# A change to a kernel

A Trainium2 kernel in Tile. Each change is traced through the code before it is run; then its result is given, and at the end why.

## The inputs

From the reference program:

~~~python
kernel_name = 'mk_gnn_resnorm_d1_gnn_r8_304728'
_drawn_inputs = setup_inputs
def setup_inputs(seed: int=0):
    np.random.seed(seed)
    _w = jnp.asarray
    def _rec_inputs():
        import jax
        import jax.numpy as jnp
        _gk = jax.random.key(seed)
        x = -0.000202 + 1 * jax.random.normal(jax.random.fold_in(_gk, 1), (12500, 64), jnp.float32)
        src = jax.random.randint(jax.random.fold_in(_gk, 2), (400000,), 0, 12500, jnp.int32)
        dst = jax.random.randint(jax.random.fold_in(_gk, 3), (400000,), 0, 12500, jnp.int32)
        _o = jnp.argsort(dst, stable=True)
        src = src[_o]
        dst = dst[_o]
        edge_attr_16 = 0.000196303 + 1.00016 * jax.random.normal(jax.random.fold_in(_gk, 11), (400000, 16), jnp.float32)
        return (x, src, dst, edge_attr_16)
    x, src, dst, edge_attr_16 = _rec_inputs()
    def _L0_gnn_setup():
        import jax, jax.numpy as jnp
        import numpy as np
        N_NODES = 12500
        N_EDGES = 200000
        HIDDEN = 64
        EDGE_DIM = 16
        key = jax.random.key(seed)
        ks = jax.random.split(key, 9)
        x = jax.random.normal(ks[0], (N_NODES, HIDDEN), dtype=jnp.float32)
        edge_index = jax.random.randint(ks[1], (2, N_EDGES), 0, N_NODES, dtype=jnp.int32)
        edge_attr = jax.random.normal(ks[2], (N_EDGES, EDGE_DIM), dtype=jnp.float32)
        s1 = 1.0 / np.sqrt(HIDDEN * 2 + EDGE_DIM)
        s2 = 1.0 / np.sqrt(HIDDEN)
        s3 = 1.0 / np.sqrt(HIDDEN * 2)
        W1 = jax.random.uniform(ks[3], (HIDDEN * 2 + EDGE_DIM, HIDDEN), jnp.float32, -s1, s1)
        b1 = jax.random.uniform(ks[4], (HIDDEN,), jnp.float32, -s1, s1)
        W2 = jax.random.uniform(ks[5], (HIDDEN, HIDDEN), jnp.float32, -s2, s2)
        b2 = jax.random.uniform(ks[6], (HIDDEN,), jnp.float32, -s2, s2)
        W3 = jax.random.uniform(ks[7], (HIDDEN * 2, HIDDEN), jnp.float32, -s3, s3)
        b3 = jax.random.uniform(ks[8], (HIDDEN,), jnp.float32, -s3, s3)
        return {'x': x, 'edge_index': edge_index, 'edge_attr': edge_attr, 'W1': W1, 'b1': b1, 'W2': W2, 'b2': b2, 'W3': W3, 'b3': b3}
    _L0_gnn_all = _L0_gnn_setup()
    _L0_gnn_in = {k: v for k, v in _L0_gnn_all.items() if k in ('W1', 'b1', 'W2', 'b2', 'W3', 'b3')}
    del _L0_gnn_all
    return {'x': x, 'src': src, 'dst': dst, 'edge_attr_16': edge_attr_16, 'L0_gnn_W1': _L0_gnn_in['W1'], 'L0_gnn_b1': _L0_gnn_in['b1'], 'L0_gnn_W2': _L0_gnn_in['W2'], 'L0_gnn_b2': _L0_gnn_in['b2'], 'L0_gnn_W3': _L0_gnn_in['W3'], 'L0_gnn_b3': _L0_gnn_in['b3']}
def setup_inputs(seed=0):
    import zlib
    import numpy as np
    out = dict(_drawn_inputs(seed))
    spreads = {}
    factors = {}
    for name, (base, spread) in spreads.items():
        noise = np.random.default_rng([zlib.crc32(name.encode()), seed]).standard_normal(out[name].shape)
        drawn = base * np.exp(spread * noise) if base else spread * noise
        out[name] = jnp.asarray(drawn.astype(out[name].dtype))
    for name, factor in factors.items():
        out[name] = (out[name] * factor).astype(out[name].dtype)
    return out
~~~

## The kernel

This version passes the check below.

~~~python
from contextlib import ExitStack
import concourse.bass as bass
import concourse.tile as tile
from concourse import mybir
from concourse.bass import ds
from concourse.masks import make_identity
from concourse._compat import with_exitstack
F32 = mybir.dt.float32
BF16 = mybir.dt.bfloat16
I32 = mybir.dt.int32
AF = mybir.ActivationFunctionType
OP = mybir.AluOpType
AX = mybir.AxisListType
PSUM = bass.MemoryType.PSUM
DRAM = bass.MemoryType.DRAM
ENG = mybir.EngineType
P = 128
G = 4
CT = 24
OT = 8
W = 112
AHEAD = 3
RAW = 14
TABLES = 4
SPAN = 6
ACOL = 27
VCOL = 16
LAG = CT * P // 32
U = 125
NACC = 4
GAHEAD = 2
@with_exitstack
def kernel_body(
    ctx: ExitStack,
    tc: tile.TileContext,
    x: bass.AP,
    xt: bass.AP,
    src_c: bass.AP,
    src_row: bass.AP,
    dst_c: bass.AP,
    dst_row: bass.AP,
    attr_t: bass.AP,
    base: bass.AP,
    w1: bass.AP,
    b1: bass.AP,
    w2: bass.AP,
    b2: bass.AP,
    w3: bass.AP,
    b3: bass.AP,
    out: bass.AP,
    edges: int,
):
    nc = tc.nc
    N, D = x.shape
    const = ctx.enter_context(tc.tile_pool(name="const", bufs=1))
    dram = ctx.enter_context(tc.tile_pool(name="dram", bufs=1, space=DRAM))
    pa = dram.tile([N, D], F32, name="pa")
    badi = const.tile([1, 1], I32, name="badi")
    ident = const.tile([P, P], F32, name="ident")
    make_identity(nc, ident)
    with ExitStack() as inner:
        windows(inner, tc, ident, badi, pa, x, xt, src_c, src_row, dst_c, dst_row, attr_t, base, w1, b1, w2, b2, w3, b3, out, edges)
    flag = nc.values_load(badi[0:1, 0:1], min_val=0, max_val=2 * P,
                          skip_runtime_bounds_check_because="a count of partitions")
    with tc.If(flag > 0):
        general(tc, ident, x, xt, src_c, dst_c, dst_row, attr_t, w1, b1, w2, b2, w3, b3, out, edges)
def windows(ctx, tc, ident, badi, pa, x, xt, src_c, src_row, dst_c, dst_row, attr_t, base, w1, b1, w2, b2, w3, b3, out, edges):
    nc = tc.nc
    N, D = x.shape
    NP = xt.shape[1]
    A = attr_t.shape[0]
    TILES = edges // P
    NCH = base.shape[1]
    assert W + A == P and N + W <= NP
    const = ctx.enter_context(tc.tile_pool(name="fconst", bufs=1))
    fast = ctx.enter_context(tc.tile_pool(name="fast", bufs=1))
    sc = fast.tile([P, TILES], I32, name="sc")
    nc.sync.dma_start(sc[:, :CT], src_c[:, :CT])
    bi = fast.tile([1, NCH], I32, name="bi")
    nc.sync.dma_start(bi, base)
    dc = fast.tile([P, TILES], I32, name="dc")
    nc.sync.dma_start(dc[:, :CT], dst_c[:, :CT])
    w1ab = const.tile([D, 2, D], F32, name="w1ab")
    nc.sync.dma_start(w1ab, w1[0:2 * D, :].rearrange("(s k) m -> k s m", k=D))
    w1d = const.tile([P, P], F32, name="w1d")
    nc.vector.memset(w1d, 0.0)
    b1s = const.tile([P, 1], F32, name="b1s")
    w2d = const.tile([P, P], F32, name="w2d")
    nc.vector.memset(w2d, 0.0)
    w3s = const.tile([P, D], F32, name="w3s")
    for s in range(2):
        h = slice(s * D, (s + 1) * D)
        nc.scalar.dma_start(w1d[h, h], w1[0:D, :])
        nc.scalar.dma_start(b1s[h, :], b1.rearrange("(k o) -> k o", o=1))
        nc.scalar.dma_start(w2d[h, h], w2)
        nc.scalar.dma_start(w3s[h, :], w3[D:2 * D, :])
    w3x = const.tile([D, D], F32, name="w3x")
    nc.scalar.dma_start(w3x, w3[0:D, :])
    b3r = const.tile([1, G, D], F32, name="b3r")
    nc.scalar.dma_start(b3r, b3.rearrange("(o i k) -> o i k", o=1, i=1).to_broadcast([1, G, D]))
    left = const.tile([1, D], F32, name="left")
    nc.scalar.dma_start(left, b2.rearrange("(o k) -> o k", o=1))
    b2p = const.tile([3, D], BF16, name="b2p")
    for s in range(3):
        part = const.tile([1, D], BF16, name=f"part{s}")
        nc.vector.tensor_copy(part, left)
        if s < 2:
            nc.vector.tensor_tensor(left, left, part, op=OP.subtract)
        nc.scalar.dma_start(b2p[s:s + 1, :], part)
    b2r = const.tile([3, OT, D], BF16, name="b2r")
    nc.vector.tensor_copy(b2r, b2p[:, None, :].to_broadcast([3, OT, D]))
    one3 = const.tile([3, P], BF16, name="one3")
    nc.vector.memset(one3, 1.0)
    ones = const.tile([1, P], F32, name="ones")
    nc.vector.memset(ones, 1.0)
    onec = const.tile([P, 1], F32, name="onec")
    nc.vector.memset(onec, 1.0)
    zero = const.tile([P, 1], F32, name="zero")
    nc.vector.memset(zero, 0.0)
    pre = ctx.enter_context(tc.tile_pool(name="pre", bufs=1))
    mis = ctx.enter_context(tc.tile_pool(name="mis", bufs=2, space=PSUM))
    XC = 2048
    xs = fast.tile([P, NP], F32, name="xs")
    def resident(s, c):
        w = min(XC, NP - c)
        nc.sync.dma_start(xs[s * D:(s + 1) * D, c:c + w], xt[:, c:c + w])
    def table(c):
        n = min(4 * P, N - c)
        if c % XC == 0:
            resident(0, c)
        ps = mis.tile([P, 4, D], F32, name="mm")
        k = (n + P - 1) // P
        for i in range(k):
            o = c + i * P
            nc.tensor.matmul(ps[:, i, :], xs[0:D, o:o + P], w1ab[:, 0, :], start=True, stop=True)
        t = pre.tile([P, 4, D], F32, name="t")
        nc.vector.tensor_copy(t[:, :k], ps[:, :k])
        f = n // P
        if f:
            nc.scalar.dma_start(pa[c:c + f * P, :].rearrange("(i p) d -> p i d", p=P), t[:, :f])
        if n % P:
            nc.scalar.dma_start(pa[c + f * P:c + n, :], t[:n % P, f, :])
    agg = fast.tile([P, NP], F32, name="agg")
    bf = fast.tile([1, NCH], F32, name="bf")
    nc.vector.tensor_copy(bf, bi)
    rowi = fast.tile([P, W], I32, name="rowi")
    nc.gpsimd.iota(rowi, pattern=[[1, W]], base=0, channel_multiplier=0)
    row = fast.tile([P, W], F32, name="row")
    nc.vector.tensor_copy(row, rowi)
    coli = fast.tile([P, 1], I32, name="coli")
    nc.gpsimd.iota(coli, pattern=[[0, 1]], base=0, channel_multiplier=1)
    colf = fast.tile([P, 1], F32, name="colf")
    nc.vector.tensor_copy(colf, coli)
    wb = fast.tile([P, NCH], F32, name="wb")
    wps = ctx.enter_context(tc.tile_pool(name="wps", bufs=1, space=PSUM))
    wrow = wps.tile([P, 512], F32, name="wrow")
    wn = wrow[:, 3 * W:3 * W + NCH]
    assert 3 * W + NCH <= 512
    pb = mis.tile([P, NCH], F32, name="mm")
    nc.tensor.matmul(pb, ones, bf, start=True, stop=True)
    nc.vector.tensor_copy(wb, pb)
    nc.vector.tensor_scalar(wn, pb, colf, None, op0=OP.add)
    xw = []
    for k in range(3):
        t = fast.tile([P, D], F32, name=f"xw{k}")
        nc.sync.dma_start(t[W:P, :], w1[2 * D:2 * D + A, :])
        xw.append(t)
    octs = []
    for c in range(NCH):
        t1 = min(TILES, (c + 1) * CT)
        octs += [(c, t, min(OT, t1 - t), t == c * CT, t + OT >= t1) for t in range(c * CT, t1, OT)]
    with tc.tile_pool(name="gat", bufs=AHEAD + 2) as gat, tc.tile_pool(name="drp", bufs=2) as drp, \
            tc.tile_pool(name="hot", bufs=3) as hot, \
            tc.tile_pool(name="ehp", bufs=4) as ehp, \
            tc.tile_pool(name="work", bufs=2) as work, tc.tile_pool(name="win", bufs=2) as win, \
            tc.tile_pool(name="ps1", bufs=2, space=PSUM) as ps1, \
            tc.tile_pool(name="ps2", bufs=2, space=PSUM) as ps2, \
            tc.tile_pool(name="psa", bufs=1, space=PSUM) as psa, \
            tc.tile_pool(name="cx", bufs=2) as cx, tc.tile_pool(name="cxi", bufs=2) as cxi, \
            tc.tile_pool(name="nx", bufs=2) as nx, tc.tile_pool(name="nv", bufs=1) as nv:
        got, loaded, made = {}, {}, {}
        pairs = list(range(RAW + SPAN, len(octs) - 1, SPAN))
        cols = {}
        def columns(o, part, parts):
            j = (o - RAW) // SPAN
            if o < RAW or j >= len(pairs):
                return
            if (o - RAW) % SPAN == 0 and part == 0:
                cols[pairs[j]] = cx.tile([P, P], F32, name="cx"), indices.pop(j)
            cx_, ix = cols[pairs[j]]
            k = (o - RAW) % SPAN
            AN = 2 * P - SPAN * VCOL
            for eng, first, share, end, copy in ((ENG.Activation, 0, ACOL, AN, nc.scalar.copy),
                                                 (ENG.DVE, AN, VCOL, 2 * P, nc.vector.tensor_copy)):
                lo, hi = first + k * share, min(first + (k + 1) * share, end)
                lo, hi = lo + (hi - lo) * part // parts, lo + (hi - lo) * (part + 1) // parts
                if lo >= hi:
                    continue
                _, regs = nc.values_load_multi_w_load_instructions(
                    ix[0:1, lo:hi], engines=(eng,), min_val=0, max_val=N - 1,
                    skip_runtime_bounds_check_because="src names a node")
                for e, r in zip(range(lo, hi), regs):
                    h = slice(e // P * D, (e // P + 1) * D)
                    copy(cx_[h, e % P:e % P + 1], xs[h, ds(r, 1)])
        indices = {}
        def index(j):
            if j < len(pairs):
                t = cxi.tile([1, 2 * P], I32, name="cxi")
                e = octs[pairs[j]][1] * P
                nc.sync.dma_start(t, src_row[:, e:e + 2 * P])
                indices[j] = t
        winrow, winreg = {}, {}
        sums = psa.tile([P, 2, W], F32, name="pg")
        def gather(o):
            c, t0, n, first, last = octs[o]
            ga = gat.tile([P, OT, D], F32, name="ga")
            if n % 2:
                nc.vector.memset(ga[:, n, :], 0.0)
            for i in range(2 if o in pairs else 0, n):
                nc.gpsimd.indirect_dma_start(
                    out=ga[:, i, :], out_offset=None, in_=x if o < RAW else pa[:, :],
                    in_offset=bass.IndirectOffsetOnAxis(ap=sc[:, t0 + i:t0 + i + 1], axis=0))
            got[o] = ga
        def window(c):
            regs = nc.values_load(bi[0:1, c:c + 1], engines=(ENG.SP, ENG.DVE), min_val=0, max_val=N - 1,
                                  skip_runtime_bounds_check_because="dst names a node")
            winreg[c] = regs
            xr = win.tile([D, W], F32, name="xr")
            nc.sync.dma_start(xr, xt[:, ds(regs, W)])
            pw = mis.tile([P, D], F32, name="mm")
            nc.tensor.matmul(pw[0:W, :], xr, w1ab[:, 1, :], start=True, stop=True)
            nc.vector.tensor_copy(xw[c % 3][0:W, :], pw[0:W, :])
            r = wrow[:, c % 3 * W:(c % 3 + 1) * W]
            nc.vector.tensor_scalar(r, row, wb[:, c:c + 1], None, op0=OP.add)
            winrow[c] = r
        def load(o):
            c, t0, n, first, last = octs[o]
            n2 = n + n % 2
            e = slice(t0 * P, (t0 + n2) * P)
            dr = drp.tile([W, OT * P], I32, name="dr")
            nc.sync.dma_start(dr[:, :n2 * P], dst_row[:, e].to_broadcast([W, n2 * P]))
            oh = hot.tile([P, OT * P], F32, name="oh")
            nc.sync.dma_start(oh[W:P, :n2 * P], attr_t[:, e])
            loaded[o] = dr, oh
        def first_layer(o):
            c, t0, n, first, last = octs[o]
            n2 = n + n % 2
            k = n2 // 2
            ga = got.pop(o)
            dr, oh = loaded.pop(o)
            nc.vector.tensor_tensor(oh[0:W, :n2 * P], dr[:, :n2 * P], wn[0:W, c:c + 1].to_broadcast([W, n2 * P]),
                                    op=OP.is_equal)
            eh = ehp.tile([P, OT, W], F32, name="eh")
            nc.vector.tensor_tensor(eh[:, :n], winrow[c][:, None, :].to_broadcast([P, n, W]),
                                    dc[:, t0:t0 + n, None].to_broadcast([P, n, W]), op=OP.is_equal)
            p1 = ps1.tile([P, OT // 2, P], F32, name="p1")
            ohv = oh.rearrange("p (i s e) -> p s i e", s=2, e=P)
            for s in range(2):
                nc.tensor.matmul(p1[s * D:(s + 1) * D, :k], xw[c % 3], ohv[:, s, :k], start=True, stop=False,
                                 skip_group_check=True)
            if o < RAW:
                pt = mis.tile([P, OT // 2, P], F32, name="mm")
                for i in range(k):
                    nc.tensor.matmul(pt[:, i, :], ga[:, 2 * i:2 * i + 2, :].rearrange("p s d -> p (s d)"), ident,
                                     start=True, stop=True)
                xg = work.tile([P, OT // 2, P], F32, name="m")
                nc.vector.tensor_copy(xg[:, :k], pt[:, :k])
                nc.tensor.matmul(p1[:, :k], w1d, xg[:, :k], start=False, stop=True, skip_group_check=True)
            if o in pairs:
                nc.tensor.matmul(p1[:, 0, :], w1d, cols.pop(o)[0], start=False, stop=False, skip_group_check=True)
            for i in range(1 if o in pairs else 0, k if o >= RAW else 0):
                nc.tensor.matmul(p1[:, i, :], ga[:, 2 * i:2 * i + 2, :].rearrange("p s d -> p (s d)"), ident,
                                 start=False, stop=(i == k - 1), skip_group_check=True)
            columns(o, 0, 2)
            h = work.tile([P, OT // 2, P], F32, name="h")
            nc.scalar.activation(h[:, :k], p1[:, :k], AF.Silu, bias=b1s)
            made[o] = h, eh
        def second_layer(o):
            c, t0, n, first, last = octs[o]
            n2 = n + n % 2
            k = n2 // 2
            h, eh = made.pop(o)
            p2 = ps2.tile([P, OT, D], F32, name="p2")
            nc.tensor.matmul(p2[:, :n2, :], one3, b2r[:, :n2, :], start=True, stop=False, skip_group_check=True)
            for i in range(k):
                nc.tensor.matmul(p2[:, 2 * i:2 * i + 2, :].rearrange("p s d -> p (s d)"), h[:, i, :], w2d,
                                 start=False, stop=(i == k - 1), skip_group_check=True)
            m = work.tile([P, OT, D], F32, name="m")
            nc.scalar.activation(m[:, :n2], p2[:, :n2], AF.Silu)
            made[o] = m, eh
        def add_up(o):
            c, t0, n, first, last = octs[o]
            m, eh = made.pop(o)
            pg = sums[:, c % 2, :]
            for i in range(n):
                s = i % 2
                nc.tensor.matmul(pg[s * D:(s + 1) * D, :], m[:, i, :], eh[:, i, :],
                                 start=(first and i < 2), stop=(last and i >= n - 2), skip_group_check=True)
            if last:
                a = agg[:, ds(winreg[c], W)]
                nc.vector.tensor_tensor(a, a, pg, op=OP.add)
        groups = [(c, min(G * P, N - c)) for c in range(0, N, G * P)]
        NG = len(groups)
        RB = 6
        v = nv.tile([P, 2 * RB, G, D], F32, name="v")
        mv = nv.tile([P, NG * G, 2], F32, name="mv")
        rstd = nv.tile([P, NG * G], F32, name="rstd")
        eps = nv.tile([P, 1], F32, name="eps")
        def node(q):
            c, n = groups[q]
            p = n // G
            assert p * G == n
            xa = nx.tile([P, G, D], F32, name="xa")
            nc.sync.dma_start(xa[:p], x[c:c + n, :].rearrange("(p i) d -> p i d", i=G))
            po = mis.tile([P, G, D], F32, name="mm")
            av = agg[:, c:c + n].rearrange("k (p i) -> k i p", i=G)
            xv = xs[0:D, c:c + n].rearrange("k (p i) -> k i p", i=G)
            nc.tensor.matmul(po[:p], ones[:, :p], b3r, start=True, stop=False, skip_group_check=True)
            for i in range(G):
                nc.tensor.matmul(po[:p, i, :], xv[:, i], w3x, start=False, stop=False, skip_group_check=True)
                nc.tensor.matmul(po[:p, i, :], av[:, i], w3s, start=False, stop=(i == G - 1), skip_group_check=True)
            z = nx.tile([P, G, D], F32, name="z")
            nc.scalar.activation(z[:p], po[:p], AF.Silu)
            vq = v[:p, q % (2 * RB)]
            nc.vector.tensor_add(vq, xa[:p], z[:p])
            st = nx.tile([P, G, 6], F32, name="st")
            for i in range(G):
                nc.vector.bn_stats(st[:p, i, :], vq[:, i, :])
                nc.vector.bn_aggr(mv[:p, q * G + i, :], st[:p, i, :])
        def roots(q0, q1):
            r = rstd[:, q0 * G:q1 * G]
            nc.scalar.activation(r, mv[:, q0 * G:q1 * G, 1], AF.Sqrt, bias=eps)
            nc.vector.reciprocal(r, r)
        def store(q):
            c, n = groups[q]
            p = n // G
            vq = v[:p, q % (2 * RB)]
            for i in range(G):
                j = q * G + i
                nc.vector.tensor_scalar(vq[:, i, :], vq[:, i, :], mv[:p, j, 0:1], rstd[:p, j:j + 1],
                                        op0=OP.subtract, op1=OP.mult)
            nc.sync.dma_start(out[c:c + n, :].rearrange("(p i) d -> p i d", i=G), vq)
        STEP = CT * P * N // edges
        due = [-(-(c + n + LAG) // STEP) for c, n in groups]
        todo = {}
        for q in range(NG):
            if due[q] < NCH:
                todo.setdefault(due[q], []).append(lambda q=q: node(q))
                if q % RB == RB - 1:
                    todo[due[q]].append(lambda q=q: roots(q - RB + 1, q + 1))
                    for r in range(RB):
                        at = min(due[q] + 1 + r // 2, NCH - 1)
                        todo.setdefault(at, []).append(lambda g=q - RB + 1 + r: store(g))
        early = sum(d < NCH for d in due)
        rest = early - early % RB
        NO = len(octs)
        for o in range(min(AHEAD, NO)):
            gather(o)
        window(0)
        load(0)
        load(1)
        tables = list(range(0, N, 4 * P))
        per = -(-len(tables) // TABLES)
        for o in range(NO):
            for c in tables[o * per:(o + 1) * per]:
                table(c)
            if o == 0:
                nc.sync.dma_start(sc[:, CT:], src_c[:, CT:])
                nc.sync.dma_start(dc[:, CT:], dst_c[:, CT:])
            if o == 0:
                for k in range(0, NP, 2048):
                    n = min(2048, NP - k)
                    nc.scalar.activation(agg[:, k:k + n], zero.to_broadcast([P, n]), AF.Copy)
            if o == RAW:
                nc.vector.memset(mv, 1.0)
                nc.vector.memset(eps, 1e-5)
            if 4 <= o < 4 + len(range(0, NP, XC)):
                resident(1, (o - 4) * XC)
            if o + 2 >= RAW and (o + 2 - RAW) % SPAN == 0:
                index((o + 2 - RAW) // SPAN)
            if o + AHEAD < NO:
                gather(o + AHEAD)
            if o + 2 < NO:
                load(o + 2)
            first_layer(o)
            if o + 2 < NO and octs[o + 2][3]:
                window(octs[o + 2][0])
            if o >= 2:
                add_up(o - 2)
            if o >= 1 and octs[o - 1][3]:
                for f in todo.get(octs[o - 1][0], []):
                    f()
            columns(o, 1, 2)
            if o >= 1:
                second_layer(o - 1)
        off = xs[:, :TILES]
        full = (TILES // CT) * CT
        nc.vector.tensor_tensor(off[:, :full].rearrange("p (c t) -> p c t", t=CT),
                                dc[:, :full].rearrange("p (c t) -> p c t", t=CT),
                                wb[:, :full // CT, None].to_broadcast([P, full // CT, CT]), op=OP.subtract)
        if full < TILES:
            nc.vector.tensor_scalar(off[:, full:], dc[:, full:], wb[:, NCH - 1:NCH], None, op0=OP.subtract)
        evi = nv.tile([P, NCH], I32, name="evi")
        nc.gpsimd.iota(evi, pattern=[[STEP, NCH]], base=0, channel_multiplier=0)
        lag = xs[:, TILES:TILES + NCH]
        nc.vector.tensor_tensor(lag, evi, wb, op=OP.subtract)
        lim = nv.tile([P, 3], F32, name="lim")
        nc.vector.tensor_reduce(lim[:, 0:1], off, AX.X, OP.min)
        nc.vector.tensor_reduce(lim[:, 1:2], off, AX.X, OP.max)
        nc.vector.tensor_reduce(lim[:, 2:3], lag, AX.X, OP.max)
        bad = nv.tile([P, 3], F32, name="bad")
        nc.vector.tensor_scalar(bad[:, 0:1], lim[:, 0:1], 0.0, None, op0=OP.is_lt)
        nc.vector.tensor_scalar(bad[:, 1:2], lim[:, 1:2], float(W - 1), None, op0=OP.is_gt)
        nc.vector.tensor_scalar(bad[:, 2:3], lim[:, 2:3], float(LAG), None, op0=OP.is_gt)
        pc = mis.tile([1, 3], F32, name="mm")
        nc.tensor.matmul(pc, onec, bad, start=True, stop=True)
        bs = nv.tile([1, 1], F32, name="bs")
        nc.vector.tensor_reduce(bs, pc, AX.X, OP.add)
        nc.vector.tensor_copy(badi, bs)
        add_up(NO - 2)
        if octs[NO - 1][3]:
            for f in todo.get(octs[NO - 1][0], []):
                f()
        second_layer(NO - 1)
        add_up(NO - 1)
        for q in range(early, NG):
            node(q)
        roots(rest, NG)
        for q in range(rest, NG):
            store(q)
@with_exitstack
def general(ctx, tc, ident, x, xt, src_c, dst_c, dst_row, attr_t, w1, b1, w2, b2, w3, b3, out, edges):
    nc = tc.nc
    N, D = x.shape
    A = attr_t.shape[0]
    turns = edges // (U * P)
    assert turns * U * P == edges
    ROWS = N + P
    dram = ctx.enter_context(tc.tile_pool(name="gdram", bufs=1, space=DRAM))
    const = ctx.enter_context(tc.tile_pool(name="gconst", bufs=1))
    pa = dram.tile([N, D], F32, name="gpa")
    pb = dram.tile([N, D], F32, name="gpb")
    accs = [dram.tile([ROWS, D], F32, name=f"acc{k}") for k in range(NACC)]
    w1ab = const.tile([D, 2, D], F32, name="gw1ab")
    nc.sync.dma_start(w1ab, w1[0:2 * D, :].rearrange("(s k) m -> k s m", k=D))
    w1c = const.tile([A, D], F32, name="w1c")
    nc.sync.dma_start(w1c, w1[2 * D:2 * D + A, :])
    b1c = const.tile([D, 1], F32, name="b1c")
    nc.sync.dma_start(b1c, b1.rearrange("(k o) -> k o", o=1))
    w2b = const.tile([D + 1, D], F32, name="w2b")
    nc.sync.dma_start(w2b[0:D, :], w2)
    nc.sync.dma_start(w2b[D:D + 1, :], b2.rearrange("(o k) -> o k", o=1))
    w3x = const.tile([D, D], F32, name="gw3x")
    nc.sync.dma_start(w3x, w3[0:D, :])
    w3b = const.tile([D + 1, D], F32, name="w3b")
    nc.sync.dma_start(w3b[0:D, :], w3[D:2 * D, :])
    nc.sync.dma_start(w3b[D:D + 1, :], b3.rearrange("(o k) -> o k", o=1))
    before = const.tile([P, P], F32, name="before")
    col = const.tile([P, P], I32, name="col")
    nc.gpsimd.iota(col, pattern=[[1, P]], base=0, channel_multiplier=-1)
    nc.vector.tensor_scalar(before, col, 0.0, None, op0=OP.is_lt)
    spare = const.tile([P, 1], F32, name="spare")
    sparei = const.tile([P, 1], I32, name="sparei")
    nc.gpsimd.iota(sparei, pattern=[[0, 1]], base=N, channel_multiplier=1)
    nc.vector.tensor_copy(spare, sparei)
    ht = []
    for k in range(3):
        h = const.tile([D + 1, G * P], F32, name=f"ht{k}")
        nc.vector.memset(h[D:D + 1, :], 1.0)
        ht.append(h)
    node_groups = [(c, min(G * P, N - c)) for c in range(0, N, G * P)]
    def tiles(c, n):
        return [(i, min(P, n - i * P)) for i in range((n + P - 1) // P)]
    with tc.tile_pool(name="gpre", bufs=3) as pre, tc.tile_pool(name="zero", bufs=1) as zp, \
            tc.tile_pool(name="gpre_ps", bufs=4, space=PSUM) as pps:
        width = ROWS * D // P
        assert width * P == ROWS * D
        zero = zp.tile([P, width], F32, name="zero")
        nc.gpsimd.memset(zero, 0.0)
        for a in accs:
            nc.scalar.dma_start(bass.AP(tensor=a.tensor, offset=a.offset, ap=[[width, P], [1, width]]), zero)
        for c, n in node_groups:
            xc = pre.tile([D, G * P], F32, name="gxc")
            nc.sync.dma_start(xc[:, :n], xt[:, c:c + n])
            ps = pps.tile([P, G, 2 * D], F32, name="gps")
            t = pre.tile([P, G, 2 * D], F32, name="gt")
            for i, p in tiles(c, n):
                nc.tensor.matmul(ps[:p, i, :], xc[:, i * P:i * P + p], w1ab.rearrange("k s m -> k (s m)"),
                                 start=True, stop=True)
                nc.vector.tensor_copy(t[:p, i], ps[:p, i])
                r = slice(c + i * P, c + i * P + p)
                nc.sync.dma_start(pa[r, :], t[:p, i, :D])
                nc.sync.dma_start(pb[r, :], t[:p, i, D:])
    groups = [(t, min(G, U - t)) for t in range(0, U, G)]
    with tc.tile_pool(name="turn", bufs=1) as turn, tc.tile_pool(name="ggat", bufs=GAHEAD + 2) as gat, \
            tc.tile_pool(name="gwork", bufs=2) as work, tc.tile_pool(name="sums", bufs=3) as sums, \
            tc.tile_pool(name="gps1", bufs=2, space=PSUM) as ps1, \
            tc.tile_pool(name="gps2", bufs=2, space=PSUM) as ps2, \
            tc.tile_pool(name="gps3", bufs=2, space=PSUM) as ps3:
        with tc.For_i(0, turns, 1) as it:
            si = turn.tile([P, U], I32, name="si")
            nc.sync.dma_start(si, src_c[:, ds(it * U, U)])
            di = turn.tile([P, U], I32, name="di")
            nc.sync.dma_start(di, dst_c[:, ds(it * U, U)])
            df = turn.tile([P, U], F32, name="df")
            nc.vector.tensor_copy(df, di)
            off = turn.tile([P, U], F32, name="goff")
            nc.vector.tensor_scalar(off, df, spare, -1.0, op0=OP.subtract, op1=OP.mult)
            got, done = {}, {}
            def gather(g):
                t0, n = groups[g]
                ga = gat.tile([P, G, D], F32, name="gga")
                gb = gat.tile([P, G, D], F32, name="gb")
                for i in range(n):
                    for o, table, ix in ((ga, pa, si), (gb, pb, di)):
                        nc.gpsimd.indirect_dma_start(
                            out=o[:, i, :], out_offset=None, in_=table[:, :],
                            in_offset=bass.IndirectOffsetOnAxis(ap=ix[:, t0 + i:t0 + i + 1], axis=0))
                at = gat.tile([A, G * P], F32, name="at")
                e = it * (U * P) + t0 * P
                nc.sync.dma_start(at[:, :n * P], attr_t[:, ds(e, n * P)])
                dr = gat.tile([P, G * P], I32, name="gdr")
                nc.sync.dma_start(dr[:, :n * P], dst_row[:, ds(e, n * P)].to_broadcast([P, n * P]))
                got[g] = ga, gb, at, dr
            def compute(g):
                t0, n = groups[g]
                ga, gb, at, dr = got.pop(g)
                w = n * P
                same = work.tile([P, G, P], F32, name="same")
                nc.vector.tensor_tensor(same[:, :n], dr.rearrange("p (g e) -> p g e", g=G)[:, :n],
                                        df[:, t0:t0 + n, None].to_broadcast([P, n, P]), op=OP.is_equal)
                earlier = work.tile([P, G, P], F32, name="earlier")
                nc.vector.tensor_tensor(earlier[:, :n], same[:, :n],
                                        before[:, None, :].to_broadcast([P, n, P]), op=OP.mult)
                cnt = work.tile([P, G], F32, name="cnt")
                nc.vector.tensor_reduce(cnt[:, :n], earlier[:, :n], AX.X, OP.add)
                move = work.tile([P, G], F32, name="move")
                nc.vector.scalar_tensor_tensor(move[:, :n], cnt[:, :n], 0.0, off[:, t0:t0 + n],
                                               op0=OP.is_gt, op1=OP.mult)
                ix = sums.tile([P, G], I32, name="ix")
                nc.vector.tensor_tensor(ix[:, :n], move[:, :n], df[:, t0:t0 + n], op=OP.add)
                p1 = ps1.tile([D, G * P], F32, name="gp1")
                nc.tensor.matmul(p1[:, :w], w1c, at[:, :w], start=True, stop=False, skip_group_check=True)
                for i in range(n):
                    c = slice(i * P, (i + 1) * P)
                    nc.tensor.matmul(p1[:, c], ga[:, i, :], ident, start=False, stop=False, skip_group_check=True)
                    nc.tensor.matmul(p1[:, c], gb[:, i, :], ident, start=False, stop=(i == n - 1),
                                     skip_group_check=True)
                h = ht[g % len(ht)]
                nc.scalar.activation(h[0:D, :w], p1[:, :w], AF.Silu, bias=b1c)
                p2 = ps2.tile([P, G, D], F32, name="gp2")
                for i in range(n):
                    nc.tensor.matmul(p2[:, i, :], h[:, i * P:(i + 1) * P], w2b, start=True, stop=True)
                m = work.tile([P, G, D], F32, name="gm")
                nc.scalar.activation(m[:, :n], p2[:, :n], AF.Silu)
                p3 = ps3.tile([P, G, D], F32, name="p3")
                for i in range(n):
                    nc.tensor.matmul(p3[:, i, :], same[:, i, :], m[:, i, :], start=True, stop=True)
                s = sums.tile([P, G, D], F32, name="s")
                nc.scalar.copy(s[:, :n], p3[:, :n])
                done[g] = s, ix
            def scatter(g):
                t0, n = groups[g]
                s, ix = done.pop(g)
                for i in range(n):
                    nc.gpsimd.indirect_dma_start(
                        out=accs[(t0 + i) % NACC][:, :],
                        out_offset=bass.IndirectOffsetOnAxis(ap=ix[:, i:i + 1], axis=0),
                        in_=s[:, i, :], in_offset=None, compute_op=OP.add)
            for g in range(min(GAHEAD, len(groups))):
                gather(g)
            for g in range(len(groups)):
                if g + GAHEAD < len(groups):
                    gather(g + GAHEAD)
                compute(g)
                if g:
                    scatter(g - 1)
            scatter(len(groups) - 1)
    with tc.tile_pool(name="ld", bufs=3) as ld, tc.tile_pool(name="nw", bufs=3) as nw, \
            tc.tile_pool(name="np1", bufs=3, space=PSUM) as np1, \
            tc.tile_pool(name="np2", bufs=3, space=PSUM) as np2:
        NG = len(node_groups)
        v = const.tile([P, NG, G, D], F32, name="gv")
        mv = const.tile([P, NG * G, 2], F32, name="gmv")
        nc.vector.memset(mv, 1.0)
        for k, (c, n) in enumerate(node_groups):
            xc = ld.tile([D, G * P], F32, name="gxn")
            nc.sync.dma_start(xc[:, :n], xt[:, c:c + n])
            pt = np1.tile([D, G * P], F32, name="pt")
            po = np2.tile([P, G, D], F32, name="gpo")
            h = ht[k % len(ht)]
            for i, p in tiles(c, n):
                r = slice(c + i * P, c + i * P + p)
                parts = []
                for q in range(NACC):
                    a = ld.tile([P, D], F32, name=f"a{q}")
                    nc.sync.dma_start(a[:p], accs[q][r, :])
                    parts.append(a)
                for q in range(1, NACC):
                    nc.vector.tensor_add(parts[0][:p], parts[0][:p], parts[q][:p])
                e = slice(i * P, i * P + p)
                nc.tensor.transpose(pt[:, e], parts[0][:p, :], ident[:p, :p])
                nc.scalar.copy(h[0:D, e], pt[:, e])
                nc.tensor.matmul(po[:p, i, :], xc[:, e], w3x, start=True, stop=False)
                nc.tensor.matmul(po[:p, i, :], h[:, e], w3b, start=False, stop=True)
                z = nw.tile([P, D], F32, name="gz")
                nc.scalar.activation(z[:p], po[:p, i], AF.Silu)
                nc.scalar.dma_start(v[:p, k, i, :], x[r, :])
                nc.vector.tensor_add(v[:p, k, i, :], v[:p, k, i, :], z[:p])
                st = nw.tile([P, 6], F32, name="gst")
                nc.vector.bn_stats(st[:p], v[:p, k, i, :])
                nc.vector.bn_aggr(mv[:p, k * G + i, :], st[:p])
        rstd = const.tile([P, NG * G], F32, name="grstd")
        eps = const.tile([P, 1], F32, name="geps")
        nc.vector.memset(eps, 1e-5)
        nc.scalar.activation(rstd, mv[:, :, 1], AF.Sqrt, bias=eps)
        nc.vector.reciprocal(rstd, rstd)
        for k, (c, n) in enumerate(node_groups):
            for i, p in tiles(c, n):
                j = k * G + i
                nc.vector.tensor_scalar(v[:p, k, i, :], v[:p, k, i, :], mv[:p, j, 0:1], rstd[:p, j:j + 1],
                                        op0=OP.subtract, op1=OP.mult)
                nc.sync.dma_start(out[c + i * P:c + i * P + p, :], v[:p, k, i, :])
def kernel(x, src, dst, edge_attr_16, L0_gnn_W1, L0_gnn_b1, L0_gnn_W2, L0_gnn_b2, L0_gnn_W3, L0_gnn_b3):
    import numpy as np
    import concourse.bacc as bacc
    from concourse.bass_utils import run_bass_kernel_spmd
    x = np.ascontiguousarray(x)
    n, d = x.shape
    e, a = edge_attr_16.shape
    tiles = e // P
    assert tiles * P == e
    pad = (tiles % 2) * P
    dst = np.asarray(dst)
    arrays = {
        "x": x,
        "xt": np.concatenate([x, np.zeros((P, d), x.dtype)]).T,
        "src_c": np.asarray(src).reshape(tiles, P).T,
        "src_row": np.asarray(src)[None],
        "dst_c": dst.reshape(tiles, P).T,
        "dst_row": np.concatenate([dst, np.full(pad, -1, dst.dtype)])[None],
        "attr_t": np.concatenate([np.asarray(edge_attr_16), np.zeros((pad, a), x.dtype)]).T,
        "base": dst[::CT * P][None],
        "w1": L0_gnn_W1, "b1": L0_gnn_b1, "w2": L0_gnn_W2, "b2": L0_gnn_b2, "w3": L0_gnn_W3, "b3": L0_gnn_b3,
    }
    arrays = {f"in_{k}": np.ascontiguousarray(v) for k, v in arrays.items()}
    nc = bacc.Bacc("TRN2", target_bir_lowering=False, num_devices=1)
    args = [nc.dram_tensor(k, v.shape, mybir.dt.from_np(v.dtype), kind="ExternalInput").ap() for k, v in arrays.items()]
    args.append(nc.dram_tensor("out_0", (n, d), F32, kind="ExternalOutput").ap())
    with tile.TileContext(nc) as tc:
        kernel_body(tc, *args, e)
    r = run_bass_kernel_spmd(nc, [arrays], core_ids=[0])
    return r.results[0]["out_0"]
~~~

## The check

Each version is built for the chip and then run in the instruction-level simulator with its race detector on. The run must end, and the outputs must be finite and agree with the reference within bounds. A version can fail by a data race, a semaphore race, a deadlock, NaN or inf, wrong values, a read of memory that it has not written, or a refusal by the build. The simulator fills memory that was never written with NaN and refuses most reads of bytes that still belong to an earlier tile. Tile gives a tile its slot at its first write; tiles of one tag take their slots in the order in which the code first writes them, while other ready work may be reordered; a deadlock over slots is found when the kernel is built. The race detector takes semaphore waits and drains, with what follows from them, as order. Queue order serves between TensorE's matmuls and transposes, except in the row-tile case below; on another engine it does not order a compute instruction's write after an earlier compute instruction's read, whatever the distance. It also counts as data races, when nothing orders them, two engines on one PSUM bank and 32-partition quadrant, reads included; two matmuls from different row tiles of one tiling mode into one bank and quadrant; and two Pool instructions in which different Q7 cores both read or both write the same 16 partitions, the cores being counted from each operand's start partition. A wait on an engine's compute instruction covers its earlier compute instructions. Most reads of SBUF or PSUM bytes last written under another tensor's name are refused, padding included.

## Change 1, to the kernel above

~~~diff
--- before.py
+++ after.py
@@ -20,11 +20,11 @@
 OT = 8
 W = 112
 AHEAD = 3
-RAW = 14
+RAW = 9
 TABLES = 4
-SPAN = 6
-ACOL = 27
-VCOL = 16
+SPAN = 4
+ACOL = 40
+VCOL = 24
 LAG = CT * P // 32
 U = 125
 NACC = 4
@@ -117,7 +117,6 @@
     nc.vector.memset(onec, 1.0)
     zero = const.tile([P, 1], F32, name="zero")
     nc.vector.memset(zero, 0.0)
-    pre = ctx.enter_context(tc.tile_pool(name="pre", bufs=1))
     mis = ctx.enter_context(tc.tile_pool(name="mis", bufs=2, space=PSUM))
     XC = 2048
     xs = fast.tile([P, NP], F32, name="xs")
@@ -126,14 +125,12 @@
         nc.sync.dma_start(xs[s * D:(s + 1) * D, c:c + w], xt[:, c:c + w])
     def table(c):
         n = min(4 * P, N - c)
-        if c % XC == 0:
-            resident(0, c)
         ps = mis.tile([P, 4, D], F32, name="mm")
         k = (n + P - 1) // P
         for i in range(k):
             o = c + i * P
             nc.tensor.matmul(ps[:, i, :], xs[0:D, o:o + P], w1ab[:, 0, :], start=True, stop=True)
-        t = pre.tile([P, 4, D], F32, name="t")
+        t = v[:, c // (4 * P) % (2 * RB)]
         nc.vector.tensor_copy(t[:, :k], ps[:, :k])
         f = n // P
         if f:
@@ -193,7 +190,8 @@
             for eng, first, share, end, copy in ((ENG.Activation, 0, ACOL, AN, nc.scalar.copy),
                                                  (ENG.DVE, AN, VCOL, 2 * P, nc.vector.tensor_copy)):
                 lo, hi = first + k * share, min(first + (k + 1) * share, end)
-                lo, hi = lo + (hi - lo) * part // parts, lo + (hi - lo) * (part + 1) // parts
+                lo, hi = lo + share * part // parts, min(hi, lo + share * (part + 1) // parts)
+                assert lo % 4 == 0
                 if lo >= hi:
                     continue
                 _, regs = nc.values_load_multi_w_load_instructions(
@@ -362,15 +360,16 @@
         tables = list(range(0, N, 4 * P))
         per = -(-len(tables) // TABLES)
         for o in range(NO):
-            for c in tables[o * per:(o + 1) * per]:
-                table(c)
             if o == 0:
                 nc.sync.dma_start(sc[:, CT:], src_c[:, CT:])
+                for c in range(0, NP, XC):
+                    resident(0, c)
                 nc.sync.dma_start(dc[:, CT:], dst_c[:, CT:])
-            if o == 0:
                 for k in range(0, NP, 2048):
                     n = min(2048, NP - k)
                     nc.scalar.activation(agg[:, k:k + n], zero.to_broadcast([P, n]), AF.Copy)
+            for c in tables[o * per:(o + 1) * per]:
+                table(c)
             if o == RAW:
                 nc.vector.memset(mv, 1.0)
                 nc.vector.memset(eps, 1e-5)
~~~

### Trace

**Step 1. The hunks in order.**
- H1: `RAW` 14→9, `SPAN` 6→4, `ACOL` 27→40, `VCOL` 16→24. Touches `pairs`, the `cx` column shares, tags `cx`/`cxi`, the switch from `x` to `pa` in `gather`, and the `mv`/`eps` memsets.
- H2: pool `pre` is removed.
- H3: `resident(0, c)` leaves `table`.
- H4: the staging tile `t` becomes a view `v[:, c // 512 % 12]`, shape [P, 4, D].
- H5: new split of `lo, hi` per part, plus `assert lo % 4 == 0`.
- H6: at `o == 0`, all `resident(0, ·)` loads and the `agg` zeroing come before the `table` calls.

**Step 2. Sizes.** N = 12500, NP = 12628, TILES = 3125, NCH = 131. There are 130·3 + 1 = 391 octs, the last with n = 5. `pairs = range(13, 390, 4)` = 13, 17, …, 389, which is 95 entries. All of them are full octs of 8 tiles.

**Step 3. Column shares and the assert (H1, H5).** AN = 256 − 4·24 = 160 = 4·40. Does any `lo` break the assert, and is any column left out?
- ACT, k = 0: part 0 is [0,20), part 1 is [20,40). k = 3: [120,140), [140,160).
- DVE, k = 0: [160,172), [172,184). k = 3: [232,244), [244,256).
- The tuple assignment uses the old `lo` on both sides. Every `lo` is a multiple of 20 or 160 + 12m, so all divide by 4.
- All 256 entries are covered once: e < 128 goes to `cx_[0:64]`, the rest to `cx_[64:128]`.
- Registers per load: ACT was 13 or 14 (27 split in two) and is now 20. DVE was 8 and is now 12. The Trainium skill does not say how many registers an engine holds. This point stays open.

**Step 4. When `cx` is filled and read.** For j = 0, trips o = 9..12 write it, with the last part at `columns(12, 1, 2)`. `first_layer(13)` does `cols.pop(13)` in a matmul, and only then `columns(13, 0, 2)` opens the tile for j = 1. For j = 94, trips 385..388 fill it and trip 389 reads it. At o = 389, j = 95 ≥ 95 returns early. At most two `cx` tiles are live against `bufs=2`. `index(j)` runs at o = 7 + 4j and is read over 9 + 4j..12 + 4j. So `index(j+2)` at 15 + 4j follows the last read of j, and two `cxi` slots suffice. The source `src_row[:, e:e+256]` for oct 389 (t0 = 3112) ends at 398592 ≤ 400000.

**Step 5. `xs` upper half before the column copies.** `4 <= o < 4 + 7` loads chunks at o = 4..10. The chunk at o = 10 covers columns 12288..12627, and the chunk at o = 9 is issued before `first_layer(9)`. Column copies now start at o = 9, before o = 10. Does a copy read `xs[64:128]` too early?
- o = 9 (k = 0): ACT entries 0..39, half 0. DVE entries 160..183, and 160 // 128 = 1, so `h = slice(64, 128)` and the copy is `xs[h, ds(r, 1)]`.
- These DVE copies read the upper half at a column r = src in 0..12499. They come in program order before `resident(1, 12288)`, which is issued at o = 10.
- In the passing code the copies began at o = 14, after all seven loads.
- In program order this is read-then-write, so any edge Tile draws holds the DMA back until after the copies. Columns 12288..12499 of the upper half are unwritten at that time.
- Whether a fault occurs depends on the data: 24 random indices, each ≥ 12288 with chance 212/12500 = 0.017. The chance that at least one hits is 1 − 0.983^24 ≈ 0.34.
- Edges concerned: e = 104·128 + 160..183 (oct 13 is chunk 4, t0 = 104).
- From o = 10 on, `resident(1, 12288)` precedes `first_layer(10)`, so later copies are covered. ACT reaches entry 128 only at k = 3.
- A hit reads bytes never written under `xs`. That gives a refusal of the read.

**Step 6. `v` as staging (H4).** `v` and `RB` are locals of `windows`, assigned before the loop calls `table`, so the closure resolves. Tables 0..24 use slots 0..11, 0..11, 0. Table 12 rewrites slot 0 on DVE after an ACT-queue DMA has read it into `pa`. Both accesses are on one tile, and Tile's access history gives the write its wait. The first `node` is due at ceil((512 + 96)/96) = 7, around o = 22, and writes `vq` fully over `[:p]` before reading it. Of `v`, `store` reads only `vq`. For table 24: n = 212, k = 2, reads `t[:, :1]` and `t[:84, 1]`, both written by `tensor_copy(t[:, :k], …)`. Its matmuls read `xs` up to 12544 ≤ 12628. `v` has one tile in a `bufs=1` tag, so no slot is contested.

**Step 7. `pa` against the earlier `RAW`.** per = 7, so tables finish at o = 3 (7, 7, 7, 4). The first `pa` gather is `gather(9)` at o = 6, after every write in program order. For o ≥ 9, `first_layer` adds gathered `pa` rows through `ident`. For pair octs it skips i = 0 and uses `cx`, which matches `range(2 if o in pairs …)`. The `pairs` start at 13 ≥ RAW.

**Step 8. Moved loads (H3, H6).** All seven lower-half loads precede the first `table`, so each matmul on `xs[0:D]` has an earlier writer. The `agg` zeroing still precedes the first `add_up` with `last` (o = 4). The `mv`/`eps` memsets at o = 9 precede `node(0)`. Removing `pre` drops only its slot waits and frees 1 KiB per partition. PSUM use is unchanged.

**Step 9. `mm` tag order.** Tables, `pt` (now only o < 9) and `pw` each are evacuated by a DVE copy right after their matmuls. With two slots, no tile waits on a later one.

**Step 10. Weighing.** No fault is certain on every input.
- The one real defect is step 5: 24 DVE copies at o = 9 may read upper-half columns not yet loaded. That happens for about a third of seeds, if the simulator checks only the element read. If it checks the whole range a dynamic slice may reach, the refusal is certain.
- The register count of step 3 is an open build risk, met earlier if real. The printed lines do not decide it.
- For a pass, the riskiest access is `xs[h, ds(r, 1)]` at o = 9, and no line closes it; only the data can.
- About two thirds of draws miss the 212 columns, so a pass is the single likeliest outcome. An unwritten read comes next, then a build refusal.

Verdict before the run: it passes the check (chance of passing: 52 in 100).

### Result

The version read memory that it had not written, or went out of bounds.

~~~text
RuntimeError: Attempt to read data for sbuf tensor xs_126 (id: 28) accessed memory that's uninitialized
~~~

## Trying a fix

Step 5 found this: the message's `xs` is read at trip 9 by DVE copies with `h = slice(64, 128)`, before `resident(1, 12288)` at trip 10. A repair must issue all seven upper-half loads before `first_layer(9)`; starting them at trip 3 keeps `RAW = 9`.

~~~diff
--- before.py
+++ after.py
@@ -374,6 +374,6 @@
                 nc.vector.memset(mv, 1.0)
                 nc.vector.memset(eps, 1e-5)
-            if 4 <= o < 4 + len(range(0, NP, XC)):
-                resident(1, (o - 4) * XC)
+            if 3 <= o < 3 + len(range(0, NP, XC)):
+                resident(1, (o - 3) * XC)
             if o + 2 >= RAW and (o + 2 - RAW) % SPAN == 0:
                 index((o + 2 - RAW) // SPAN)
~~~

The seven loads now fall on trips 3 to 9, and the last precedes `first_layer(9)`, so every column copy has an earlier writer for whatever index it reads. No tile, slot or byte is added, and nothing touches the upper half before trip 3. The build already got through, so the register count is likely settled. What remains is a fault hidden behind the aborted run, chiefly in the reuse of `v` as staging, where Tile should order the accesses. Chance of passing: 88 in 100.

The patched version passed the check.

The run confirms that, with the last load on trip 9 instead of 10, the check passes at the new shares; it was not run on a chip. The patch cures the fault, drops no part of the change and gives up only one trip of delay before the loads. "A repair must issue" is too strong: giving DVE only entries below 128 on trip 9 would also keep its copies to the loaded lower half.

## Why change 1 failed

The rule that decides the case comes from the code: a register-indexed read is safe on every input only if every column that its index may take was written earlier. The same loads stand in the kernel before the change, where `RAW = 14` put the first copy after the last of them.

By the code, a chip would copy stale SBUF bytes into `cx` for any index of 12288 or more in the trip 9 copies and compute a wrong edge message (not run).

The trace in hindsight. Step 5 reached the cause, and its numbers recount correctly: entries 160..183, t0 = 104, and a chance of 0.34.

Step 10 went wrong. It concluded "About two thirds of draws miss the 212 columns, so a pass is the single likeliest outcome." The two thirds count as a pass only if the simulator tests the addressed element alone, and no line printed before the run shows that it does. The same step had noted that a range check makes refusal certain. At even weight on the two readings, failure comes to 0.5 + 0.5·0.34 = 0.67. The printed `max_val=N - 1` showed that the read may reach columns not yet loaded.

The register count, left open in step 3, was no fault: the failing version built and ran, and the patched version passed with the same shares. One slip in step 3: the old ACT share at k = 5 was 25, split 12 and 13.

To carry over. When a change starts register-indexed reads of a tile earlier in a loop that loads the tile in chunks, compare the trip of the first read, per partition half, with the trip of the last chunk's load. If the index range reaches an unloaded chunk, count it as an open fault even when most inputs would miss it.
